# A change to a kernel

A Trainium2 kernel in raw Bass. Each change is traced through the code before it is run; then its result is given, and at the end why.

## The inputs

From the reference program:

~~~python
kernel_name = 'mk_adaln_d1_jaxref_r4_26d60f'
~~~

The reference program's inputs, by name, type and shape:

~~~text
L0_attn_X: float32 [2, 1024, 512]
L0_attn_W_in: float32 [512, 1536]
L0_attn_b_in: float32 [1536]
L0_attn_W_out: float32 [512, 512]
L0_attn_b_out: float32 [512]
L0_attn_gamma: float32 [512]
L0_attn_beta: float32 [512]
L0_ffn_gate_w: float32 [512, 8]
L0_ffn_w_gate: float32 [8, 512, 352]
L0_ffn_w_up: float32 [8, 512, 352]
L0_ffn_w_down: float32 [8, 352, 512]
L0_ffn_sw_gate: float32 [512, 704]
L0_ffn_sw_up: float32 [512, 704]
L0_ffn_sw_down: float32 [704, 512]
L0_c: float32 [2, 512]
L0_wmod: float32 [512, 3072]
~~~

## The kernel

This version passes the check below. Parts that the changes do not touch are left out, as marked.

~~~python
import numpy as np
import concourse.bass as bass
from concourse import mybir
from contextlib import ExitStack
F32, F32R, I32 = mybir.dt.float32, mybir.dt.float32r, mybir.dt.int32
ALU, ACT, AX = mybir.AluOpType, mybir.ActivationFunctionType, mybir.AxisListType
P = 128
B, S, D = 2, 1024, 512
T = B * S
NT = T // P
GT = 4
GN = GT * P
NG = T // GN
DC = D // P
ROT = D // 2
EPS = 1e-5
E, H, HS = 8, 352, 704
SM = [min(P, HS - P * m) for m in range(-(-HS // P))]
RM = [min(P, H - P * m) for m in range(-(-H // P))]
NS, NR = len(SM), len(RM)
CT = 5
CAP = CT * P
# ... lines 23 to 25 left out
HALF = CAP // 2
EW = 2 * DC * H + NR * D
MOD = ["sa", "ca", "ga", "sb", "cb", "gb"]
WEIGHTS = ["sa", "ca", "K", "V", "ga", "sb", "cb", "gb", "Q", "O"]
PIECES = [(w, h) for w in WEIGHTS for h in range(2)]
PIECES += [(w, k) for k in range(DC) for w in ("sgate", "sup")]
PIECES += [("sdown", k) for k in range(NS // 2)]
MODS = [w for w in WEIGHTS if w in MOD]
EARLY = 8
SPLITS = [p for p in PIECES if p[0] not in MOD]
def build(nc, X, W_in, b_in, W_out, b_out, gamma, beta, gate_w, w_gate, w_up, w_down,
# ... lines 37 to 39 left out
    mod_d = dram("mod_d", [B, 6 * D])
# ... lines 41 to 45 left out
    with ctx:
        ctx.enter_context(nc.allow_non_contiguous_dma(reason="vectors of a few hundred values"))
        def sem(name):
            return ctx.enter_context(nc.semaphore(name))
        def region(stack):
            return lambda name, shape, dt=F32: stack.enter_context(nc.sbuf_tensor(name, shape, dt))
        sb = region(ctx)
        with ExitStack() as r_phase:
            al = region(r_phase)
# ... lines 55 to 57 left out
        with ExitStack() as start:
            al = region(start)
            al("xt_head", [P, NG // 2, 2 * DC * GN])
            early = al("early", [P, EARLY, 2 * D])
        xt = sb("xt", [P, NG, 2, DC, GN], F32R)
        with ExitStack() as a1_phase:
            al = region(a1_phase)
            wkv = al("wkv", [P, 2, 2, DC, D], F32R)
            cos = al("cos", [P, S])
            sin = al("sin", [P, S])
            sq = al("sq", [P, 2, GN])
        with ExitStack() as r_phase:
            ew1 = region(r_phase)("ew1", [P, 2, EW], F32R)
        sgu = sb("sgu", [P, 2, 2, DC, HS], F32R)
        bc_s = sb("bc_s", [P, B, D])
        bc_c = sb("bc_c", [P, B, D])
        bc_ga = sb("bc_ga", [P, B, D])
        bc_gb = sb("bc_gb", [P, B, D])
        bout, mabs = bc_gb[:, 0, :], bc_gb[0:B, 1, :]
# ... lines 77 to 80 left out
        cT = sb("cT", [P, DC, B])
        scT = sb("scT", [P, DC, B])
# ... lines 83 to 85 left out
        a_col = sb("a_col", [P, B, 2, DC])
# ... lines 87 to 98 left out
        si = sb("si", [P, 2, CT], I32)
        wc = sb("wc", [P, 2, 2, CT])
        begin = sb("begin", [P, 5])
# ... lines 102 to 120 stand in the diff
            stage = al("stage", [P, 2, 2 * D])
            rows = al("rows", [P, GT, D])
            hx = al("hx", [P, GT, D])
        with ExitStack() as s_phase:
            al = region(s_phase)
            with ExitStack() as r_phase:
                al2 = region(r_phase)
# ... lines 128 to 132 left out
            gtS = al("gtS", [P, 2, NS, GN], F32R)
            xrow = al("xrow", [P, 2, D])
            srow = al("srow", [P, 2, D])
            with ExitStack() as routing:
                al2 = region(routing)
# ... lines 138 to 158 left out
        a1_rows = (rows, rows1)
        ygate = bc_gb
        bank = [ctx.enter_context(nc.psum_tensor(f"bank{i}", [P, GN], F32)) for i in range(8)]
        T_BANKS, KV_BANKS, NORM_BANK, W_BANK = (0, 1), (2, 3, 4, 5), 6, 7
        GATE_BANKS, UP_BANKS, DOWN_BANKS, RT_BANKS = (2, 4), (3, 5), (6, 7), (0, 1)
        Q_BANKS, Y_BANKS, T2_BANKS, LG_BANK = (2, 3, 4), (6, 7), (0, 5), 1
        consts = sem("consts")
        small_in, bias_in, table_in = sem("small_in"), sem("bias_in"), sem("table_in")
        c_in = sem("c_in")
# ... lines 168 to 174 stand in the diff
        dve_step, pool_step, act_step = sem("dve_step"), sem("pool_step"), sem("act_step")
        ve_ready, rs_ready = sem("ve_ready"), sem("rs_ready")
        h_ready, h_read, base_ready = sem("h_ready"), sem("h_read"), sem("base_ready")
        base_out = [sem(f"base_out{j}") for j in range(2 * GT)]
        xn_ready, t_mm, t_hi, t_lo = sem("xn_ready"), sem("t_mm"), sem("t_hi"), sem("t_lo")
        kv_mm, kv_copied, sq_ready, sq_mm = sem("kv_mm"), sem("kv_copied"), sem("sq_ready"), sem("sq_mm")
        v_turned, prod, nrm_ready, w_ready = sem("v_turned"), sem("prod"), sem("nrm_ready"), sem("w_ready")
        w_mm, a_done, a_ready = sem("w_mm"), sem("a_done"), sem("a_ready")
# ... lines 183 to 208 left out
        EW_PART = [(0, DC * H), (DC * H, 2 * DC * H), (2 * DC * H, EW)]
        def arrived(eng, n):
            if n < EARLY:
                return eng.wait_ge(early_in[n], 16)
            n -= EARLY
            eng.wait_ge(piece_in[n % 2], 16 * (n // 2 + 1 + (n == len(PIECES) - EARLY - 1)))
        def piece_slot(n):
            return early[:, n, :] if n < EARLY else stage[:, n % 2, :]
# ... lines 217 to 223 stand in the diff
            if w in ("sgate", "sup"):
                return [(sgu[:, part, w == "sup", h, :], src[:, 0:HS])]
            if w == "sdown":
                return [(sd[0:SM[m], part, m, :], src[0:SM[m], (m % 2) * D:(m % 2 + 1) * D]) for m in (2 * h, 2 * h + 1)]
            ks = slice(2 * h, 2 * h + 2)
            src = src.rearrange("p (k n) -> p k n", k=2)
            if w == "O":
                return [(wo[:, part, ks, :], src)]
            dst = wq[:, part, ks, :] if w == "Q" else wkv[:, part, w == "V", ks, :]
            return [(dst[:, :, 0:ROT].rearrange("p k (two f) -> p k two f", two=2),
                     src[:, :, 0:ROT].rearrange("p k (f two) -> p k two f", two=2)),
                    (dst[:, :, ROT:D], src[:, :, ROT:D])]
        block = ctx.enter_context(nc.Block())
        @block.sync
        def _(sp):
            def load_piece(n):
                if n >= EARLY + 2:
                    w, h = PIECES[n - 2]
                    if w in MOD:
                        sp.wait_ge(mod_mm, 2 * MODS.index(w) + h + 1)
                    else:
                        sp.wait_ge(lo_done, SPLITS.index(PIECES[n - 2]) + 1)
                w, h = PIECES[n]
                dst = piece_slot(n)
                arrives = early_in[n] if n < EARLY else piece_in[n % 2]
                half = slice(2 * h * P, 2 * (h + 1) * P)
                if w in ("sgate", "sup"):
                    src = (sw_gate if w == "sgate" else sw_up)[h * P:(h + 1) * P, :]
                    sp.dma_start(dst[:, 0:HS], src).then_inc(piece_in[n % 2], 16)
                    return
                if w == "sdown":
                    at = 2 * h * P
                    dst = dst.rearrange("p (k n) -> p k n", k=2)
                    if n < len(PIECES) - 1:
                        sp.dma_start(dst, sw_down[at:at + 2 * P, :].rearrange("(k p) n -> p k n", k=2))\
                            .then_inc(piece_in[n % 2], 16)
                    else:
                        sp.dma_start(dst[:, 0, :], sw_down[at:at + P, :]).then_inc(piece_in[n % 2], 16)
                        sp.dma_start(dst[0:SM[-1], 1, :], sw_down[at + P:HS, :]).then_inc(piece_in[n % 2], 16)
                    return
                dst = dst.rearrange("p (k n) -> p k n", k=2)
                if w == "O" and h == 0:
                    src = W_out[0:ROT, :].rearrange("(p k) n -> p k n", k=2)
                elif w == "O":
                    src = W_out[half, :].rearrange("(k p) n -> p k n", k=2)
                else:
                    col = D * ("Q", "K", "V").index(w) if w in "QKV" else D * MOD.index(w)
                    src = (W_in if w in "QKV" else wmod)[half, col:col + D].rearrange("(k p) n -> p k n", k=2)
                sp.dma_start(dst, src).then_inc(arrives, 16)
# ... lines 273 to 281 left out
            def store_mod(i):
                col = D * MOD.index(MODS[i])
                sp.wait_ge(mod_row, i + 1)
                sp.dma_start(mod_d[:, col:col + D], mrow[:, :]).then_inc(mod_out, 16)
            def spread_mod(i):
                w = MODS[i]
                col = D * MOD.index(w)
                sp.wait_ge(mod_out, 16 * (i + 1))
                dst = {"sa": bc_s, "ca": bc_c, "ga": bc_ga, "sb": bc_s, "cb": bc_c, "gb": bc_gb}[w]
                if w in ("sb", "cb"):
                    sp.wait_ge(h_ready, NT)
# ... lines 293 to 299 stand in the diff
                load_piece(n)
            for t in range(GT):
                load_x(t)
            for n in range(4, EARLY):
# ... lines 304 to 314 stand in the diff
                sp.dma_start(b_col[:, i, 0:2], seg[0:ROT].rearrange("(p k) -> p k", k=2)).then_inc(bias_in, 16)
                sp.dma_start(b_col[:, i, 2:4], seg[ROT:D].rearrange("(k p) -> p k", p=P)).then_inc(bias_in, 16)
            for t in range(GT, 2 * GT):
                load_x(t)
            sp.dma_start(cos[:, :], cos_t).then_inc(table_in, 16)
            sp.dma_start(sin[:, :], sin_t).then_inc(table_in, 16)
# ... lines 321 to 323 left out
            load_piece(10)
            load_piece(11)
# ... lines 326 to 329 left out
            load_piece(12)
            load_piece(13)
# ... lines 332 to 335 left out
            load_piece(14)
            load_piece(15)
# ... lines 338 to 340 left out
            load_piece(16)
            load_piece(17)
            spread_mod(3)
            spread_mod(4)
            load_piece(18)
            load_piece(19)
# ... lines 347 to 356 left out
            load_piece(20)
            load_piece(21)
            for g in range(NG):
# ... lines 360 to 363 left out
                load_piece(22 + 2 * g)
                load_piece(23 + 2 * g)
# ... lines 366 to 373 left out
            load_piece(30)
# ... lines 375 to 387 left out
            def load_expert(w, par, pieces=range(3)):
                e = w % E if isinstance(w, int) else sp.snap(w % E)
                before = None if isinstance(w, int) else [sp.snap(3 * w + q - 1) for q in range(3)]
                for q in pieces:
# ... lines 392 to 396 left out
                    if q < 2:
                        src = (w_gate, w_up)[q][bass.ds(e, 1), :, :].rearrange("e (k p) n -> p (e k) n", p=P)
                        dst = ewst[:, slot, 0:DC * H].rearrange("p (k n) -> p k n", k=DC)
                        sp.dma_start(dst, src).then_inc(ew_in[q], 16)
                    else:
                        full = H // P
                        dst = ewst[:, slot, 0:full * D].rearrange("p (k n) -> p k n", k=full)
                        src = w_down[bass.ds(e, 1), 0:full * P, :].rearrange("e (k p) n -> p (e k) n", p=P)
                        sp.dma_start(dst, src).then_inc(ew_in[q], 16)
# ... lines 406 to 412 left out
            for t in range(NT):
                if t == 2 * GT:
                    sp.wait_ge(slot_out, 16 * 2 * NT)
                    sp.dma_start(tab[:, 0:COLS, :], slot_d.rearrange("(p c) two -> p c two", p=P)).then_inc(tab_in, 16)
                    sp.wait_ge(lo_done, len(SPLITS))
# ... lines 418 to 427 left out
        def _(pool):
            steps = [0]
            def link(ins):
                steps[0] += 1
                ins.then_inc(pool_step, 1)
                pool.wait_ge(pool_step, steps[0])
# ... lines 434 to 443 left out
            def norm_power(n):
                pool.wait_ge(ve_ready, n + 1)
                pool.tensor_tensor(rs[:, :], ve[:, :], nhalf[:, 0:GT], ALU.pow).then_inc(rs_ready, 1)
            def add_bias(g, j):
# ... lines 448 to 450 left out
                pool.tensor_tensor(hb[:, j % 2, :], hx[:, j, :], bout, ALU.add).then_inc(h_read, 1)
            def finish_base(g, j):
                row = a1_rows[g % 2][:, j, :]
                pool.wait_ge(h_read, GT * g + j + 1)
                link(pool.tensor_tensor(hb[:, j % 2, :], hb[:, j % 2, :], bc_ga[:, g // (NG // B), :], ALU.mult))
                pool.tensor_tensor(row, row, hb[:, j % 2, :], ALU.add).then_inc(base_ready, 1)
            def base_start(g):
                add_bias(g, 0)
                add_bias(g, 1)
                norm_power(2 * g + 1)
            def base_rest(g):
                finish_base(g, 0)
                add_bias(g, 2)
                finish_base(g, 1)
                add_bias(g, 3)
                finish_base(g, 2)
# ... lines 467 to 500 stand in the diff
                    pool.wait_ge(h2_half, GT * g + j + 1)
                    pool.tensor_tensor(hx[:, j, :], hx[:, j, :], bc_s[:, g // 2, :], ALU.add).then_inc(h2_ready, 1)
            for j in range(GT):
                pool.wait_ge(x2_out[j], 16 * NG)
            pool.wait_ge(lo_done, len(SPLITS))
# ... lines 506 to 526 left out
            def scatter(u, par):
                pool.tensor_copy(si[:, par, :], tab[:, bass.ds(u * CT, CT), 0]).then_inc(si_ready, 1)
                pool.wait_ge(si_ready, u + 1)
                for j in range(CT):
                    pool.wait_ge(y_ready, CT * u + j + 1 + 1)
                    pool.nop(nofuse=True)
                    pool.indirect_dma_start(out=out, out_offset=bass.IndirectOffsetOnAxis(ap=si[:, par, j:j + 1], axis=0),
                                            in_=y[:, j, :], in_offset=None, compute_op=ALU.add).then_inc(y_out, 16)
# ... lines 535 to 552 left out
        def _(act):
            def split_hi(n):
                w, h = PIECES[n]
                arrived(act, n)
                for dst, src in split_views(n, 0):
                    last = nc.scalar.activation(dst, src, ACT.Copy)
                last.then_inc(hi_done, 1)
            def transposed(g):
                for k in range(DC):
# ... lines 562 to 565 left out
                    src = bank[T_BANKS[k % 2]][:, :]
                    nc.scalar.activation(atmp[:, k % 2, :], src, ACT.Identity,
                                         bias=gb_col[:, 1, k:k + 1], scale=gb_col[:, 0, k:k + 1])
                    nc.scalar.activation(xt[:, g, 0, k, :], src, ACT.Identity, bias=gb_col[:, 1, k:k + 1],
                                         scale=gb_col[:, 0, k:k + 1]).then_inc(t_hi, 1)
            def copy_kv(g, n):
# ... lines 572 to 584 stand in the diff
            act.wait_ge(c_in, 16 * B)
            nc.scalar.activation(scT[:, :, :], cT[:, :, :], ACT.Silu).then_inc(sc_ready, 1)
            for n in range(4, 8):
# ... lines 588 to 605 left out
            def scaled_q(g):
                b = g // 2
                act.wait_ge(a_ready, b + 1)
                for m in range(DC):
                    act.wait_ge(q_mm, DC * g + m + 1)
                    if g == 0:
                        act.wait_ge(t_lo, NT)
                        act.wait_ge(a_done, NT)
# ... lines 614 to 618 left out
                    src = bank[Q_BANKS[(DC * g + m) % 3]][:, :]
                    col = dict(bias=a_col[:, b, 1, m:m + 1], scale=a_col[:, b, 0, m:m + 1])
                    nc.scalar.activation(tmp[:, m, :], src, ACT.Identity, **col)
                    nc.scalar.activation(qa[:, 0, m, :], src, ACT.Identity, **col).then_inc(qa_hi, 1)
            def transposed2(g):
                for k in range(DC):
                    n = DC * g + k
                    act.wait_ge(t2_mm, n + 1)
                    src = bank[T2_BANKS[k % 2]][:, :]
# ... lines 628 to 631 left out
            def s_silu_of(g, m):
# ... lines 633 to 637 left out
                nc.scalar.activation(gbuf[n % 3][0:r, :], bank[GATE_BANKS[m % 2]][0:r, :], ACT.Silu).then_inc(s_silu, 1)
# ... lines 639 to 653 left out
            def expert_hi(w, par, q):
                lo, hi = EW_PART[q]
# ... lines 656 to 659 left out
                if q < 2:
                    nc.scalar.activation(ew[par][:, 0, lo:hi], ewst[:, slot, 0:hi - lo], ACT.Copy).then_inc(ew_hi, 1)
# ... lines 662 to 664 left out
                nc.scalar.activation(ew[par][0:RM[-1], 0, lo + full:hi], ewst[0:RM[-1], slot, full:NR * D], ACT.Copy)\
                    .then_inc(ew_hi, 1)
            def picked_hi(w, par, steps):
                for s in steps:
                    act.wait_ge(rt_mm, CT * w + s + 1)
                    src = bank[RT_BANKS[(par + s) % 2]]
                    if s < DC:
                        nc.scalar.activation(ht[par][:, 0, s, 0:GN], src[:, :], ACT.Copy).then_inc(rt_hi, 1)
# ... lines 673 to 681 left out
            def r_silu_of(u, par, c):
# ... lines 683 to 686 left out
                nc.scalar.activation(gbuf[c % 3][0:r, 0:HALF], bank[GATE_BANKS[c % 2]][0:r, 0:HALF], ACT.Silu)\
# ... lines 688 to 697 left out
            act.wait_ge(a_done, NT)
# ... lines 699 to 741 left out
        def _(dve):
            steps = [0]
            def link(ins):
                steps[0] += 1
                ins.then_inc(dve_step, 1)
                dve.wait_ge(dve_step, steps[0])
            def split_lo(n):
                i = SPLITS.index(PIECES[n])
                arrived(dve, n)
                dve.wait_ge(hi_done, i + 1)
                his = split_views(n, 0)
                for (dst, src), (hi, _) in zip(split_views(n, 1), his):
                    last = dve.tensor_tensor(dst, src, hi.bitcast(F32), ALU.subtract)
                last.then_inc(lo_done, 1)
# ... lines 756 to 762 stand in the diff
                if w in ("sa", "sb"):
                    dve.tensor_copy(row, src).then_inc(mod_row, 1)
                elif w in ("ca", "cb"):
                    dve.tensor_scalar_add(row, src, 1.0).then_inc(mod_row, 1)
                else:
                    link(dve.tensor_copy(row, src))
                    link(dve.scalar_tensor_tensor(mabs, row, -1.0, row, ALU.mult, ALU.max))
                    dve.tensor_scalar(row, row, 0.0, 2.0, ALU.is_ge, ALU.mult)
                    link(dve.tensor_scalar_max(mabs, mabs, 0.25))
                    dve.scalar_tensor_tensor(row, row, -1.0, mabs, ALU.add, ALU.mult)\
                        .then_inc(mod_row, 1)
# ... lines 774 to 781 left out
            def norm_rows(j, dst, src):
                return dve.tensor_scalar(dst[:, j, :], src[:, j, :], mv[:, j, 0:1], rs[:, j:j + 1],
                                         ALU.subtract, ALU.mult)
# ... lines 785 to 788 left out
            def first_norm(g):
                b = g // (NG // B)
                dve.wait_ge(rs_ready, 2 * g + 1)
                if g:
                    dve.wait_ge(h_read, GT * g)
                for j in range(GT):
# ... lines 795 to 801 stand in the diff
                for j in range(GT):
                    dve.tensor_tensor(hx[:, j, :], hx[:, j, :], bc_s[:, b, :], ALU.add).then_inc(h_ready, 1)
                dve.wait_ge(h_ready, GT * (g + 1))
# ... lines 805 to 811 left out
            def transposed_lo(g):
                for k in range(DC):
                    dve.wait_ge(t_hi, DC * g + k + 1)
                    dve.tensor_tensor(xt[:, g, 1, k, :], atmp[:, k % 2, :], xt[:, g, 0, k, :].bitcast(F32),
# ... lines 816 to 840 stand in the diff
            def finish_a(b):
                n = NG // B
                dve.wait_ge(a_done, DC * n * (b + 1))
# ... lines 844 to 858 stand in the diff
                    x_statistics(g + 1)
                if g:
                    sum_products(g - 1)
                if g == 2:
                    finish_a(0)
                if g + 1 < NG:
                    first_norm(g + 1)
# ... lines 866 to 871 stand in the diff
                else:
                    split_lo(16)
                    split_lo(17)
                product(g, 3)
# ... lines 876 to 878 left out
                dve.tensor_copy(nrm[:, :, :], bank[NORM_BANK][:, 0:2 * GT].rearrange("p (t k) -> p t k", k=2))\
                    .then_inc(nrm_ready, 1)
                if g < 3:
                    mod_vector(3 + g)
            sum_products(NG - 1)
            finish_a(1)
            split_lo(18)
            split_lo(19)
            def qa_lo_parts(g):
                for m in range(DC):
                    dve.wait_ge(qa_hi, DC * g + m + 1)
                    dve.tensor_tensor(qa[:, 1, m, :], tmp[:, m, :], qa[:, 0, m, :].bitcast(F32), ALU.subtract)\
                        .then_inc(qa_lo, 1)
            def residual(g):
                for j in range(GT):
                    t = GT * g + j
                    dve.wait_ge(y_mm, t + 1)
                    link(dve.tensor_tensor(ygate[:, j % 2, :], bank[Y_BANKS[t % 2]][:, :], bc_ga[:, g // (NG // B), :],
                                           ALU.mult))
                    dve.wait_ge(base_in[j], 16 * (g + 1))
                    dve.tensor_tensor(rows[:, j, :], rows[:, j, :], ygate[:, j % 2, :], ALU.add).then_inc(x2_ready, 1)
                dve.wait_ge(x2_ready, GT * (g + 1))
                statistics(rows)
            def ffn_norm(g):
# ... lines 903 to 910 left out
                for j in range(GT):
                    dve.tensor_tensor(hx[:, j, :], hx[:, j, :], bc_c[:, g // (NG // B), :], ALU.mult)\
                        .then_inc(h2_half, 1)
            def transposed2_lo(g):
                for k in range(DC):
                    dve.wait_ge(t2_hi, DC * g + k + 1)
                    dve.tensor_tensor(xt[:, g, 1, k, :], tmp[:, k, :], xt[:, g, 0, k, :].bitcast(F32),
                                      ALU.subtract).then_inc(t2_lo, 1)
            def s_mul_of(g, m):
# ... lines 920 to 922 left out
                dve.tensor_tensor(gbuf[n % 3][0:r, :], gbuf[n % 3][0:r, :], bank[UP_BANKS[m % 2]][0:r, :], ALU.mult)\
                    .then_inc(s_mul, 1)
            def s_lo_of(g, m):
# ... lines 926 to 928 left out
                dve.tensor_tensor(gtS[0:r, 1, m, :], gbuf[n % 3][0:r, :], gtS[0:r, 0, m, :].bitcast(F32), ALU.subtract)\
                    .then_inc(s_lo, 1)
            def shared(g):
                for m in range(NS):
# ... lines 933 to 935 left out
                    if g == 0 and m >= 3:
                        split_lo(25 + m)
                s_lo_of(g, NS - 1)
            def shared_rows(g, tiles=range(GT)):
                b = g // (NG // B)
                for j in tiles:
                    t = GT * g + j
                    dve.wait_ge(s_down_mm, t + 1)
                    link(dve.tensor_tensor(srow[:, t % 2, :], bank[DOWN_BANKS[t % 2]][:, :], bc_gb[:, b, :], ALU.mult))
                    dve.wait_ge(x2_in[t % 2], 16 * (t // 2 + 1))
                    dve.tensor_tensor(xrow[:, t % 2, :], xrow[:, t % 2, :], srow[:, t % 2, :], ALU.add).then_inc(s_row, 1)
            full_e = [P, NT, E]
            def gate_scores():
                dve.wait_ge(lg_mm, NG)
                link(dve.tensor_copy(lg[:, :, :], bank[LG_BANK][:, 0:NT * E].rearrange("p (t e) -> p t e", e=E)))
# ... lines 951 to 961 left out
            def second():
                top(1)
                dve.tensor_tensor(both[:, :, :], oh[:, 0, :, :], oh[:, 1, :, :], ALU.add).then_inc(both_ready, 1)
# ... lines 965 to 970 left out
            def slots():
# ... lines 972 to 977 left out
                at, step = 1, 1
                while step < NT:
                    dve.tensor_copy(upto[:, 3 - at, 0:step, :], upto[:, at, 0:step, :])
                    link(dve.tensor_tensor(upto[:, 3 - at, step:NT, :], upto[:, at, step:NT, :],
                                           upto[:, at, 0:NT - step, :], ALU.add))
                    at, step = 3 - at, 2 * step
                link(dve.tensor_reduce(cntf[:, 0:1], upto[:, at, NT - 1, :], AX.X, ALU.max))
                link(dve.tensor_single_scalar(cntf[:, 1:2], cntf[:, 0:1], float(CAP), ALU.is_gt))
                for r in range(2, ROUNDS):
                    link(dve.scalar_tensor_tensor(cntf[:, 1:2], cntf[:, 0:1], float(CAP * r), cntf[:, 1:2], ALU.is_gt, ALU.add))
                link(dve.tensor_scalar(cntf[:, 1:2], cntf[:, 1:2], E / 2, E / 2, ALU.mult, ALU.add))
                dve.tensor_copy(loops[:, :], cntf[:, 1:2]).then_inc(loops_ready, 1)
                link(dve.tensor_tensor(upto[:, 0, :, :], upto[:, at, :, :], upto[:, 0, :, :], ALU.subtract))
                link(dve.tensor_tensor(within[:, :, :], within[:, :, :], upto[:, 0, :, :], ALU.add))
                for k in range(2):
                    link(dve.tensor_tensor(upto[:, 1 + k, :, :], oh[:, k, :, :], within[:, :, :], ALU.mult))
                    link(dve.tensor_reduce(rr[:, k, :, 0], upto[:, 1 + k, :, :], AX.X, ALU.add))
# ... lines 995 to 997 left out
                for r in range(2, ROUNDS):
                    link(dve.scalar_tensor_tensor(flat(rd), flat(rr), float(CAP * r), flat(rd), ALU.is_ge, ALU.add))
                link(dve.scalar_tensor_tensor(flat(rr), flat(rd), -float(CAP), flat(rr), ALU.mult, ALU.add))
                link(dve.tensor_single_scalar(flat(qq), flat(rr), float(P), ALU.is_ge))
                for r in range(2, CT):
                    link(dve.scalar_tensor_tensor(flat(qq), flat(rr), float(P * r), flat(qq), ALU.is_ge, ALU.add))
                link(dve.scalar_tensor_tensor(flat(rr), flat(qq), -float(P), flat(rr), ALU.mult, ALU.add))
                link(dve.tensor_scalar(flat(sl), flat(ix), float(CT), float(E * CT), ALU.mult, ALU.add))
                link(dve.scalar_tensor_tensor(flat(sl), flat(rd), float(E * CT), flat(sl), ALU.mult, ALU.add))
                link(dve.tensor_tensor(flat(sl), flat(sl), flat(qq), ALU.add))
                link(dve.scalar_tensor_tensor(flat(sl), flat(rr), float(COLS), flat(sl), ALU.mult, ALU.add))
                link(dve.tensor_copy(sidx[:, :], flat(sl)))
                dve.tensor_copy(rec[:, :, :, :].bitcast(F32)[:, :, :, 1], wt[:, :, :, 0]).then_inc(slots_ready, 1)
            def columns():
# ... lines 1012 to 1014 left out
                dve.scalar_tensor_tensor(w01[:, 0, :], tab[:, :, 0], float(S), bits, ALU.is_lt, ALU.mult)
                link(dve.scalar_tensor_tensor(w01[:, 1, :], tab[:, :, 0], float(S), bits, ALU.is_ge, ALU.mult))
                dve.drain().then_inc(cols_ready, 1)
            def expert_lo(w, par, q):
                lo, hi = EW_PART[q]
                slot = (par + q) % 2
                dve.wait_ge(ew_hi, 3 * w + q + 1)
                parts = [(P, lo, hi, 0)]
                if q == 2:
                    full = H // P * D
                    parts = [(P, lo, lo + full, 0), (RM[-1], lo + full, hi, full)]
                for r, a, z, at in parts:
                    last = dve.tensor_tensor(ew[par][0:r, 1, a:z], ewst[0:r, slot, at:at + z - a],
                                             ew[par][0:r, 0, a:z].bitcast(F32), ALU.subtract)
                last.then_inc(ew_lo, 1)
            def picked_lo(w, par, steps):
                for s in steps:
                    dve.wait_ge(rt_hi, CT * w + s + 1)
                    src = bank[RT_BANKS[(par + s) % 2]][:, :]
                    at = (slice(s, s + 1), slice(0, GN)) if s < DC else (slice(0, DC), slice(GN, CAP))
                    src = src.rearrange("p (k t) -> p k t", k=1 if s < DC else DC)
                    dve.tensor_tensor(ht[par][:, 1, at[0], at[1]], src, ht[par][:, 0, at[0], at[1]].bitcast(F32),
                                      ALU.subtract).then_inc(rt_lo, 1)
            def turn_columns(w, par):
                dve.tensor_copy(wc[:, par, :, :], w01[:, :, bass.ds(w * CT, CT)]).then_inc(wc_ready, 1)
            def select_gb(u, par, j):
                dve.wait_ge(gs_ready, CT * u + j + 1)
                dve.scalar_tensor_tensor(gsel[:, j, :], bc_gb[:, 0, :], wc[:, par, 0, j:j + 1], gsel[:, j, :],
                                         ALU.mult, ALU.add).then_inc(gsel_ready, 1)
            def r_mul_of(u, c):
# ... lines 1045 to 1047 left out
                dve.tensor_tensor(gbuf[c % 3][0:r, 0:HALF], gbuf[c % 3][0:r, 0:HALF], bank[UP_BANKS[c % 2]][0:r, 0:HALF], ALU.mult)\
                    .then_inc(r_mul, 1)
            def r_lo_of(u, c):
                half, m = divmod(c, NR)
                r, at = RM[m], slice(half * HALF, (half + 1) * HALF)
                dve.wait_ge(r_hi, 2 * NR * u + c + 1)
                dve.tensor_tensor(gtR[0:r, 1, m, at], gbuf[c % 3][0:r, 0:HALF], gtR[0:r, 0, m, at].bitcast(F32), ALU.subtract)\
                    .then_inc(r_lo, 1)
            def expert_rows(u, j, par):
                dve.wait_ge(down_mm, CT * u + j + 1 + 1)
                if j == 0:
                    dve.wait_ge(gsel_ready, CT * u + CT)
                    dve.wait_ge(added, u + 1)
# ... lines 1061 to 1067 stand in the diff
                residual(g)
                if g:
                    transposed2_lo(g - 1)
                ffn_norm(g)
                if g + 1 < NG:
                    qa_lo_parts(g + 1)
# ... lines 1074 to 1080 stand in the diff
            shared(1)
            slots()
            shared_rows(1)
# ... lines 1084 to 1119 left out
        def _(pe):
            def product3(dst, a, b, first, last):
                nc.tensor.matmul(dst, a[0], b[0], start=first, stop=False)
                nc.tensor.matmul(dst, a[0], b[1], start=False, stop=False)
# ... lines 1124 to 1130 stand in the diff
                for h in range(2):
# ... lines 1132 to 1138 stand in the diff
                pe.wait_ge(xn_ready, GT * (g + 1))
                for k in range(DC):
                    n = DC * g + k
                    if n >= 2:
                        pe.wait_ge(t_hi, n - 1)
                    for j in range(GT):
                        last = nc.tensor.transpose(bank[T_BANKS[k % 2]][:, j * P:(j + 1) * P],
                                                   xn[:, j, k * P:(k + 1) * P], ident[:, :])
                    last.then_inc(t_mm, 1)
            def kv_matmul(g, n):
# ... lines 1149 to 1152 left out
                for k in range(DC):
                    if n == 0:
                        pe.wait_ge(t_lo, DC * g + k + 1)
                    last = product3(bank[KV_BANKS[n % 4]][:, :],
# ... lines 1157 to 1159 left out
            def square_sums(g, n):
# ... lines 1161 to 1164 left out
                for j in range(GT):
                    last = nc.tensor.matmul(bank[NORM_BANK][:, 2 * j + i:2 * j + i + 1], sq[:, n % 2, j * P:(j + 1) * P],
# ... lines 1167 to 1169 left out
            def spread_weights(g):
                pe.wait_ge(w_ready, g + 1)
                pe.wait_ge(mod_row, min(4 + g, 6))
                if g:
                    pe.wait_ge(a_done, DC * g)
                for j in range(GT):
                    last = nc.tensor.matmul(bank[W_BANK][:, j * P:(j + 1) * P], wtok[:, j:j + 1].to_broadcast([P, P]),
                                            ident[:, :], start=True, stop=True)
                last.then_inc(w_mm, 1)
            def q_matmul(g, chunks=range(DC)):
                for m in chunks:
# ... lines 1181 to 1183 left out
                    for k in range(DC):
                        last = product3(bank[Q_BANKS[n % 3]][:, :], [wq[:, s, k, m * P:(m + 1) * P] for s in range(2)],
                                        [xt[:, g, s, k, :] for s in range(2)], k == 0, k == DC - 1)
                    last.then_inc(q_mm, 1)
            pe.wait_ge(consts, 4)
# ... lines 1189 to 1196 stand in the diff
                    kv_matmul(g, n)
                    if n == 0 and g:
                        spread_weights(g - 1)
# ... lines 1200 to 1203 left out
                if g < 3:
                    mod_matmul(3 + g)
                if g == NG - 1:
                    pe.wait_ge(lo_done, 6)
# ... lines 1208 to 1212 left out
            pe.wait_ge(lo_done, 8)
            def shared_gate_up(g):
                for m in range(NS):
# ... lines 1216 to 1218 left out
                    for i, to in enumerate((GATE_BANKS, UP_BANKS)):
                        for k in range(DC):
                            last = product3(bank[to[m % 2]][0:r, :], [sgu[:, s, i, k, m * P:m * P + r] for s in range(2)],
                                            [xt[:, g, s, k, :] for s in range(2)], k == 0, k == DC - 1)
                    last.then_inc(s_gu_mm, 1)
            def shared_down(g, pairs=range(GT // 2)):
                for pair in pairs:
                    for chunks in (range(NS - 1), range(NS - 1, NS)):
                        for j in (2 * pair, 2 * pair + 1):
# ... lines 1228 to 1230 left out
                            for m in chunks:
# ... lines 1232 to 1234 left out
                                last = product3(bank[DOWN_BANKS[t % 2]][:, :],
# ... lines 1236 to 1239 left out
            def turn_rows(w, par, steps):
                for s in steps:
# ... lines 1242 to 1245 left out
                    for i in range(DC):
                        j, k = (i, s) if s < DC else (DC, i)
                        last = nc.tensor.transpose(bank[RT_BANKS[(par + s) % 2]][:, i * P:(i + 1) * P],
                                                   picked[:, j, k * P:(k + 1) * P], ident[:, :])
                    last.then_inc(rt_mm, 1)
            def expert_gate_up(u, par):
                for c in range(2 * NR):
                    half, m = divmod(c, NR)
                    r, at = RM[m], slice(half * HALF, (half + 1) * HALF)
# ... lines 1255 to 1258 left out
                    for i, to in enumerate((GATE_BANKS, UP_BANKS)):
                        for k in range(DC):
                            col = (i * DC + k) * H + m * P
                            last = product3(bank[to[c % 2]][0:r, 0:HALF], [ew[par][:, s, col:col + r] for s in range(2)],
                                            [ht[par][:, s, k, at] for s in range(2)], k == 0, k == DC - 1)
                    last.then_inc(gu_mm, 1)
                    turn_rows(u + 1, 1 - par, ROWS_AT[c])
            def expert_down(u, par):
                pe.wait_ge(ew_lo, 3 * u + 3)
                for j in range(CT):
# ... lines 1269 to 1273 left out
                    for m in range(NR):
                        r, col = RM[m], 2 * DC * H + m * D
                        last = product3(bank[DOWN_BANKS[(par + j) % 2]][:, :],
# ... lines 1277 to 1318 left out
            pe.wait_ge(lo_done, SPLITS.index(("sup", DC - 1)) + 1)
# ... lines 1320 to 1323 left out
            pe.wait_ge(lo_done, len(SPLITS))
# ... lines 1325 to 1373 left out
~~~

## The check

Each version is built for the chip and then run in the instruction-level simulator with its race detector on. The run must end, and the outputs must be finite and agree with the reference within bounds. A version can fail by a data race, a semaphore race, a deadlock, NaN or inf, wrong values, a read of memory that it has not written, or a refusal by the build. The simulator fills memory that was never written with NaN and refuses most reads of bytes that still belong to an earlier tile.

## Change 1, to the kernel above

~~~diff
--- before.py
+++ after.py
@@ -102,19 +102,22 @@
         with ExitStack() as a_phase:
             al = region(a_phase)
             with ExitStack() as a1_phase:
-                rows1 = region(a1_phase)("rows1", [P, GT, D])
+                al1 = region(a1_phase)
+                rows1 = al1("rows1", [P, GT, D])
+                rk = al1("rk", [P, 2, GN])
+                rv = al1("rv", [P, 2, GN])
             wq = al("wq", [P, 2, DC, D], F32R)
             with ExitStack() as a1_phase:
                 al1 = region(a1_phase)
                 xn = al1("xn", [P, GT, D])
                 hb = al1("hb", [P, 2, D])
+                v12 = al1("v12", [P, 2, GN])
             wo = al("wo", [P, 2, DC, D], F32R)
             with ExitStack() as a1_phase:
                 al1 = region(a1_phase)
                 atmp = al1("atmp", [P, 2, GN])
-                kv = al1("kv", [P, 5, GN])
-                rk = al1("rk", [P, 2, GN])
-                rv = al1("rv", [P, 2, GN])
+                kt = al1("kt", [P, 2, DC, GN])
+                v03 = al1("v03", [P, GN])
                 mrow = al1("mrow", [B, D])
             qa = al("qa", [P, 2, DC, GN], F32R)
             tmp = al("tmp", [P, DC, GN])
@@ -168,7 +171,8 @@
         sc_ready = sem("sc_ready")
         early_in = [sem(f"early_in{i}") for i in range(EARLY)]
         piece_in = [sem(f"piece_in{i}") for i in range(2)]
-        mod_mm, mod_row, mod_out, bc_in = sem("mod_mm"), sem("mod_row"), sem("mod_out"), sem("bc_in")
+        mod_mm, mod_row, mod_out = sem("mod_mm"), sem("mod_row"), sem("mod_out")
+        bc_in = [sem(f"bc_in{i}") for i in range(len(MODS))]
         bout_in = sem("bout_in")
         hi_done, lo_done = sem("hi_done"), sem("lo_done")
         x_in = [sem(f"x_in{j}") for j in range(2 * GT)]
@@ -217,7 +221,10 @@
         def tile_rows(ap, t):
             return ap[t * P:(t + 1) * P, :]
         KV_ORDER = [(0, 0), (0, 1), (1, 0), (1, 1), (0, 2), (1, 2), (0, 3), (1, 3)]
-        KV_SLOT = [0, 1, 2, 3, 2, 3, 4, 3]
+        def kv_slot(g, i, m):
+            if i == 0:
+                return kt[:, g % 2, m, :]
+            return v12[:, m - 1, :] if m in (1, 2) else v03[:, :]
         def split_views(n, part):
             w, h = PIECES[n]
             src = piece_slot(n)
@@ -293,7 +300,7 @@
                 if w == "gb":
                     sp.wait_ge(h_read, NT)
                     sp.wait_ge(x2_ready, NT)
-                sp.dma_start(dst[:, :, :], mod_d[:, col:col + D].partition_broadcast(P)).then_inc(bc_in, 16)
+                sp.dma_start(dst[:, :, :], mod_d[:, col:col + D].partition_broadcast(P)).then_inc(bc_in[i], 16)
             for b in range(B):
                 sp.dma_start(cT[:, :, b], c[b, :].rearrange("(k p) -> p k", p=P)).then_inc(c_in, 16)
             for n in range(4):
@@ -304,11 +311,11 @@
                 load_piece(n)
             sp.dma_start(gb_col[:, 0, :], gamma.rearrange("(k p) -> p k", p=P)).then_inc(small_in, 16)
             sp.dma_start(gb_col[:, 1, :], beta.rearrange("(k p) -> p k", p=P)).then_inc(small_in, 16)
+            load_piece(8)
+            load_piece(9)
             for i in range(2):
                 store_mod(i)
                 spread_mod(i)
-            load_piece(8)
-            load_piece(9)
             sp.dma_start(bout, b_out.partition_broadcast(P)).then_inc(bout_in, 16)
             for i, part in enumerate((1, 2, 0)):
                 seg = b_in[part * D:(part + 1) * D]
@@ -467,34 +474,48 @@
                 finish_base(g, 3)
             def turn_v(g):
                 at = slice((g * GN) % S, (g * GN) % S + GN)
+                even, odd = kv_slot(g, 1, 0), kv_slot(g, 1, 1)
                 pool.wait_ge(kv_copied, 8 * g + 4)
-                pool.tensor_tensor(rv[:, 0, :], kv[:, 2, :], cos[:, at], ALU.mult)
-                link(pool.tensor_tensor(rv[:, 1, :], kv[:, 3, :], sin[:, at], ALU.mult))
-                pool.tensor_tensor(kv[:, 2, :], kv[:, 2, :], sin[:, at], ALU.mult)
-                link(pool.tensor_tensor(kv[:, 3, :], kv[:, 3, :], cos[:, at], ALU.mult))
-                link(pool.tensor_tensor(kv[:, 3, :], kv[:, 2, :], kv[:, 3, :], ALU.add))
-                pool.tensor_tensor(kv[:, 2, :], rv[:, 0, :], rv[:, 1, :], ALU.subtract).then_inc(v_turned, 1)
+                pool.tensor_tensor(rv[:, 0, :], even, cos[:, at], ALU.mult)
+                link(pool.tensor_tensor(rv[:, 1, :], odd, sin[:, at], ALU.mult))
+                pool.tensor_tensor(even, even, sin[:, at], ALU.mult)
+                link(pool.tensor_tensor(odd, odd, cos[:, at], ALU.mult))
+                link(pool.tensor_tensor(odd, even, odd, ALU.add))
+                pool.tensor_tensor(even, rv[:, 0, :], rv[:, 1, :], ALU.subtract).then_inc(v_turned, 1)
             def token_weights(g):
                 pool.wait_ge(nrm_ready, g + 1)
                 if g:
                     pool.wait_ge(w_mm, g)
                 link(pool.tensor_tensor(rnm[:, :, :], nrm[:, :, :], nhalf[:, :].rearrange("p (t k) -> p t k", k=2), ALU.pow))
                 pool.tensor_tensor(wtok[:, :], rnm[:, :, 0], rnm[:, :, 1], ALU.mult).then_inc(w_ready, 1)
+            def split_kv_lo(n):
+                arrived(pool, n)
+                pool.wait_ge(hi_done, SPLITS.index(PIECES[n]) + 1)
+                for (dst, src), (hi, _) in zip(split_views(n, 1), split_views(n, 0)):
+                    last = pool.tensor_tensor(dst, src, hi.bitcast(F32), ALU.subtract)
+                last.then_inc(lo_done, 1)
             norm_power(0)
+            split_kv_lo(4)
+            split_kv_lo(5)
             pool.wait_ge(bout_in, 16)
             base_start(0)
-            pool.wait_ge(bc_in, 16 * 3)
+            split_kv_lo(6)
+            split_kv_lo(7)
+            norm_power(2)
+            pool.wait_ge(bc_in[2], 16)
             base_rest(0)
             pool.wait_ge(table_in, 16 * 3)
             for g in range(NG):
                 if g + 1 < NG:
-                    norm_power(2 * g + 2)
+                    if g:
+                        norm_power(2 * g + 2)
                     base_start(g + 1)
                 turn_v(g)
                 if g + 1 < NG:
                     base_rest(g + 1)
                 token_weights(g)
-            pool.wait_ge(bc_in, 16 * 5)
+            pool.wait_ge(bc_in[3], 16)
+            pool.wait_ge(bc_in[4], 16)
             for g in range(NG):
                 norm_power(2 * NG + g)
                 for j in range(GT):
@@ -572,13 +593,13 @@
                 i, m = KV_ORDER[n]
                 N = 8 * g + n
                 act.wait_ge(kv_mm, N + 1)
-                if n < 4 and g:
-                    act.wait_ge(a_done, DC * g)
-                if n >= 4:
-                    act.wait_ge(prod, DC * g + (1, 2, 2, 3)[n - 4])
+                if i == 0 and g >= 2:
+                    act.wait_ge(a_done, DC * (g - 1))
+                if i and (g or m == 3):
+                    act.wait_ge(prod, DC * g + (0, -2, -1, 1)[m])
                 bias = b_col[:, i, m:m + 1]
                 src = bank[KV_BANKS[n % 4]][:, :]
-                nc.scalar.activation(kv[:, KV_SLOT[n], :], src, ACT.Identity, bias=bias).then_inc(kv_copied, 1)
+                nc.scalar.activation(kv_slot(g, i, m), src, ACT.Identity, bias=bias).then_inc(kv_copied, 1)
                 if N >= 2:
                     act.wait_ge(sq_mm, N - 1)
                 nc.scalar.activation(sq[:, n % 2, :], src, ACT.Square, bias=bias).then_inc(sq_ready, 1)
@@ -756,7 +777,7 @@
             def mod_vector(i):
                 w = MODS[i]
                 row = mrow[:, :]
-                src = bank[W_BANK][0:B, :]
+                src = bank[NORM_BANK if i == 1 else W_BANK][0:B, :]
                 dve.wait_ge(mod_mm, 2 * i + 2)
                 if i:
                     dve.wait_ge(mod_out, 16 * i)
@@ -795,7 +816,8 @@
                     last = norm_rows(j, hx, a1_rows[g % 2])
                 link(last)
                 if g == 0:
-                    dve.wait_ge(bc_in, 16 * 2)
+                    dve.wait_ge(bc_in[0], 16)
+                    dve.wait_ge(bc_in[1], 16)
                 for j in range(GT):
                     last = dve.tensor_tensor(hx[:, j, :], hx[:, j, :], bc_c[:, b, :], ALU.mult)
                 link(last)
@@ -816,25 +838,26 @@
                                       ALU.subtract).then_inc(t_lo, 1)
             def turn_k(g):
                 at = slice((g * GN) % S, (g * GN) % S + GN)
+                even, odd = kv_slot(g, 0, 0), kv_slot(g, 0, 1)
                 dve.wait_ge(kv_copied, 8 * g + 2)
-                dve.tensor_tensor(rk[:, 0, :], kv[:, 0, :], cos[:, at], ALU.mult)
-                link(dve.tensor_tensor(rk[:, 1, :], kv[:, 1, :], sin[:, at], ALU.mult))
-                dve.tensor_tensor(kv[:, 0, :], kv[:, 0, :], sin[:, at], ALU.mult)
-                link(dve.tensor_tensor(kv[:, 1, :], kv[:, 1, :], cos[:, at], ALU.mult))
-                link(dve.tensor_tensor(kv[:, 1, :], kv[:, 0, :], kv[:, 1, :], ALU.add))
-                link(dve.tensor_tensor(kv[:, 0, :], rk[:, 0, :], rk[:, 1, :], ALU.subtract))
-                dve.wait_ge(v_turned, g + 1)
-                dve.tensor_tensor(kv[:, 0, :], kv[:, 0, :], kv[:, 2, :], ALU.mult).then_inc(prod, 1)
-                dve.tensor_tensor(kv[:, 1, :], kv[:, 1, :], kv[:, 3, :], ALU.mult).then_inc(prod, 1)
+                dve.tensor_tensor(rk[:, 0, :], even, cos[:, at], ALU.mult)
+                link(dve.tensor_tensor(rk[:, 1, :], odd, sin[:, at], ALU.mult))
+                dve.tensor_tensor(even, even, sin[:, at], ALU.mult)
+                link(dve.tensor_tensor(odd, odd, cos[:, at], ALU.mult))
+                link(dve.tensor_tensor(odd, even, odd, ALU.add))
+                link(dve.tensor_tensor(even, rk[:, 0, :], rk[:, 1, :], ALU.subtract))
             def product(g, m):
-                dve.wait_ge(kv_copied, 8 * g + 2 * m + 2)
-                s = (0, 0, 2, 4)[m]
-                dve.tensor_tensor(kv[:, s, :], kv[:, s, :], kv[:, 3, :], ALU.mult).then_inc(prod, 1)
+                if m < 2:
+                    dve.wait_ge(v_turned, g + 1)
+                else:
+                    dve.wait_ge(kv_copied, 8 * g + 2 * m + 2)
+                k = kv_slot(g, 0, m)
+                dve.tensor_tensor(k, k, kv_slot(g, 1, m), ALU.mult).then_inc(prod, 1)
             def sum_products(g):
                 dve.wait_ge(w_mm, g + 1)
                 dve.wait_ge(prod, DC * (g + 1))
                 for m in range(DC):
-                    weighted = kv[:, (0, 1, 2, 4)[m], :]
+                    weighted = kv_slot(g, 0, m)
                     dve.tensor_tensor_reduce(out=weighted, in0=weighted,
                                              in1=bank[W_BANK][:, :], scale=1.0, scalar=0.0, op0=ALU.mult,
                                              op1=ALU.add, accum_out=a_part[:, g, m:m + 1]).then_inc(a_done, 1)
@@ -844,15 +867,14 @@
                 link(dve.tensor_tensor(a_col[:, b, 0, :], a_part[:, n * b, :], a_part[:, n * b + 1, :], ALU.add))
                 link(dve.tensor_scalar(a_col[:, b, 0, :], a_col[:, b, 0, :], 0.5, 0.5, ALU.mult, ALU.add))
                 dve.tensor_tensor(a_col[:, b, 1, :], a_col[:, b, 0, :], b_col[:, 2, :], ALU.mult).then_inc(a_ready, 1)
+            mod_vector(0)
             x_statistics(0)
-            mod_vector(0)
             mod_vector(1)
-            for n in range(4, 8):
-                split_lo(n)
+            mod_vector(2)
             first_norm(0)
             second_norm(0)
             transposed_lo(0)
-            mod_vector(2)
+            dve.wait_ge(lo_done, 4)
             dve.wait_ge(table_in, 16 * 3)
             for g in range(NG):
                 if g + 1 < NG:
@@ -866,6 +888,8 @@
                 turn_k(g)
                 if g + 1 < NG:
                     second_norm(g + 1)
+                product(g, 0)
+                product(g, 1)
                 product(g, 2)
                 if g + 1 < NG:
                     transposed_lo(g + 1)
@@ -1061,7 +1085,8 @@
                 dve.tensor_tensor(y[:, j, :], bank[DOWN_BANKS[(par + j) % 2]][:, :], gsel[:, j, :], ALU.mult)\
                     .then_inc(y_ready, 1)
             qa_lo_parts(0)
-            dve.wait_ge(bc_in, 16 * 5)
+            dve.wait_ge(bc_in[3], 16)
+            dve.wait_ge(bc_in[4], 16)
             for g in range(NG):
                 for n in range(20 + 2 * g, 22 + 2 * g):
                     split_lo(n)
@@ -1074,7 +1099,7 @@
             shared(0)
             transposed2_lo(NG - 1)
             gate_scores()
-            dve.wait_ge(bc_in, 16 * 6)
+            dve.wait_ge(bc_in[5], 16)
             first()
             shared_rows(0)
             second()
@@ -1124,7 +1149,7 @@
                 return nc.tensor.matmul(dst, a[1], b[0], start=False, stop=last)
             def mod_matmul(i):
                 w = MODS[i]
-                if i:
+                if i >= 2:
                     pe.wait_ge(mod_row, i)
                 if i > 3:
                     pe.wait_ge(a_done, DC * (i - 3))
@@ -1132,7 +1157,7 @@
                     n = PIECES.index((w, h))
                     arrived(pe, n)
                     for k in range(2):
-                        last = nc.tensor.matmul(bank[W_BANK][0:B, :], scT[:, 2 * h + k, :], piece_slot(n)[:, k * D:(k + 1) * D],
+                        last = nc.tensor.matmul(bank[NORM_BANK if i == 1 else W_BANK][0:B, :], scT[:, 2 * h + k, :], piece_slot(n)[:, k * D:(k + 1) * D],
                                                 start=h + k == 0, stop=h + k == 2)
                     last.then_inc(mod_mm, 1)
             def transposes(g):
@@ -1189,8 +1214,8 @@
             pe.wait_ge(sc_ready, 1)
             mod_matmul(0)
             mod_matmul(1)
+            mod_matmul(2)
             transposes(0)
-            mod_matmul(2)
             pe.wait_ge(lo_done, 4)
             for g in range(NG):
                 for n in range(8):
~~~

### Trace

1. Hunks in order:
   - SBUF layout: `rk`, `rv` move beside `rows1` under `wq`; new `v12` sits beside `xn`, `hb` under `wo`; `kt`, `v03` replace `kv` under `qa`/`tmp`.
   - `bc_in` becomes six semaphores.
   - `kv_slot` replaces `KV_SLOT`.
   - `spread_mod` increments `bc_in[i]`.
   - Pieces 8 and 9 load before `store_mod(0)`.
   - Pool: `turn_v` uses `v03`, `v12`; new `split_kv_lo` for pieces 4 to 7; `norm_power(2)` moves earlier; `bc_in` waits are split.
   - ACT: the waits in `copy_kv` change.
   - DVE: `mod_vector` reads NORM_BANK (6) for i=1; the prologue is reordered; `turn_k` loses its products, and `product` covers m=0..3.
   - PE: `mod_matmul(1)` uses bank 6 without a `mod_row` wait; `mod_matmul(2)` precedes `transposes(0)`.

2. Layout, in fp32 elements per partition.
   - `rows1` 2048 + `rk` 1024 + `rv` 1024 = 4096 = `wq`.
   - `xn` 2048 + `hb` 1024 + `v12` 1024 = 4096 = `wo`.
   - `atmp` 1024 + `kt` 4096 + `v03` 512 + `mrow` 512 = 6144 = `qa` 4096 + `tmp` 2048. The old third group was 1024+2560+1024+1024+512 = 6144.
   
   No group exceeds its overlay, and `mrow` keeps offset 5632.

3. Does a Q weight overwrite live `rk` or `rv`? `wq` part 0 (hi) covers elements 0..2047, exactly `rows1` as before. Part 1 (lo) is written by DVE: `split_lo(16)` lands on `rk`, `split_lo(17)` on `rv`. Both run at g=3 after products 0 to 2. The last `rk` read is `link(dve.tensor_tensor(even, rk...))`, already waited. The last `rv` read increments `v_turned` to 4, and `product(3, 0)` waits `v_turned >= 4` earlier on DVE. Both overwrites are ordered.

4. `wo` part 1: piece 18 covers `hb` as before, piece 19 covers `v12`. The last `v12` readers are `product(3,1)` and `product(3,2)`. `sum_products(3)` waits `prod >= 16` before `split_lo(19)`. For `qa`/`tmp`, `scaled_q(0)` waits `t_lo` 16 and `a_done` 16, after the last touch of `kt` and `v03`.

5. `kt` reuse. ACT at g=2 overwrites `kt[0]` after `a_done >= 4`, which is `sum_products(0)`; at g=3 it waits 8, which is `sum_products(1)`. g=0 and g=1 use fresh halves. The formula matches the two-deep buffer.

6. V slots. The offsets `(0, -2, -1, 1)[m]` are added to 4g, and products run in order 0,1,2,3.
   - m=0 reuses `v03` after `product(g-1,3)`, count 4g.
   - m=1 reuses `v12[0]` after `product(g-1,1)`, count 4g-2.
   - m=2 reuses `v12[1]` after `product(g-1,2)`, count 4g-1.
   - m=3 reuses `v03` after `product(g,0)`, count 4g+1.
   
   At g=0 only m=3 waits, for 1. At g=3 the thresholds are 12, 10, 11, 13. `product(g,0)` follows `v_turned`, so Pool is finished with `v03` too. All four counts agree.

7. Are product inputs ready? For m=0,1, `turn_k` links its results and `v_turned` covers Pool's linked odd half and final even half. For m=2, `kv_copied >= 8g+6` covers n=4 and n=5. For m=3, 8g+8 covers n=6 and n=7.

8. Could postponed products 0 and 1 deadlock? They now follow `second_norm(g+1)`. ACT n=7 waits for 4g+1, where it formerly waited for product m=2, itself after `second_norm`. The n=2 wait on the previous group's last product is weaker than the old `a_done` DC*g. `product(g,2)` needs only n<=5, before the ACT wait. No cycle appears.

9. Modulation start-up. PE runs `mod_matmul(0)` into bank 7 and `mod_matmul(1)` into bank 6, so DVE may read 7 during the write of 6. `mod_matmul(2)` waits `mod_row >= 2`: banks 7 and 6 have both been read. `square_sums` later reuses bank 6 behind that wait on PE. `spread_weights(0)` waits `mod_row` 4, and `mod_matmul(3)` waits 3. No collision found.

10. Can SP block `mod_matmul(2)`? It needs pieces 8 and 9 (`ga`). `if n >= EARLY + 2` starts at 10, so both issue unconditionally before `store_mod(0)`; `arrived` waits for 16 on `piece_in[0]` and `piece_in[1]`. `mod_vector(1)` needs `mod_out` 16 from `store_mod(0)`, which needs only `mod_row` 1; `mod_vector(2)` needs 32 from `store_mod(1)`. That chain advances.

11. `lo_done` now has two incrementing engines. Pool gives 1..4 for pieces 4..7 in order; DVE first increments at piece 16, after `dve.wait_ge(lo_done, 4)`. PE's 4 is therefore met by Pool alone, and its 6 needs Pool's four and DVE's first two. The increments are ordered.

12. `split_kv_lo` data: it waits for the piece and for `hi_done` 1..4. The operands are SBUF, which GpSimd can access, and the access shapes are those DVE used. The second tensor_tensor has the same core-to-partition mapping as the first; the Trainium skill's GPSIMD page warns of reads of partitions another core wrote, which does not occur here. `early` lies on `xt` groups 2 and 3; PE waits `lo_done` 4 before `transposes(2)`, and ACT writes there only after that PE work.

13. Pool order. `norm_power(0)` needs `x_statistics(0)`. `base_start(0)` needs `first_norm(0)` and bout, with `norm_power(1)` inside. Splits 6 and 7 precede `norm_power(2)`, which waits `ve_ready` 3 from `x_statistics(1)`. DVE reaches that after `lo_done` 4, already supplied. `first_norm(1)` waits `h_read` 4, supplied by `base_rest(0)` after `norm_power(2)`, while DVE has already issued the statistics. At g=0 `if g:` skips the duplicate. Calls stay 0,1,2,3,... on `rs`.

14. DVE no longer waits for ga's spread directly, though `residual` reads `bc_ga`. Is it unordered? Pool waits `bc_in[2]` and later increments `v_turned`, on which DVE waits in every group, so the DMA is ordered transitively. `bc_s` and `bc_c` are covered by `bc_in[0]`, `[1]`, then `[3]`, `[4]`; `bc_gb` by `bc_in[5]`. The body of `second_norm` and the waits of `add_bias` are left out.

15. The riskiest new access is DVE's piece-17 low part over Pool's `rv`, closed by `dve.wait_ge(v_turned, g + 1)`. The other delicate point, shared `lo_done`, is closed by `dve.wait_ge(lo_done, 4)`. No fault was found, so the forecast is that the version passes.

Verdict before the run: it passes the check (chance of passing: 84 in 100).

### Result

The version passed the check.

## Why change 1 passed

A near version failed with a semaphore race:

~~~text
SemaphoreRace: SP (I-95) increments semaphore 119:bc_in from 32 to 48 and is not ordered after DVE (I-1903)'s wait for it >= 32, which can be met by SP (I-73) (incremented it to 16), SP (I-77) (incremented it to 32) and also by SP (I-77) (incremented it to 32) and this update: on hardware the wait may pass after either.
~~~

From that version to this one:

~~~diff
--- before.py
+++ after.py
@@ -172,5 +172,6 @@
         early_in = [sem(f"early_in{i}") for i in range(EARLY)]
         piece_in = [sem(f"piece_in{i}") for i in range(2)]
-        mod_mm, mod_row, mod_out, bc_in = sem("mod_mm"), sem("mod_row"), sem("mod_out"), sem("bc_in")
+        mod_mm, mod_row, mod_out = sem("mod_mm"), sem("mod_row"), sem("mod_out")
+        bc_in = [sem(f"bc_in{i}") for i in range(len(MODS))]
         bout_in = sem("bout_in")
         hi_done, lo_done = sem("hi_done"), sem("lo_done")
@@ -300,5 +301,5 @@
                     sp.wait_ge(h_read, NT)
                     sp.wait_ge(x2_ready, NT)
-                sp.dma_start(dst[:, :, :], mod_d[:, col:col + D].partition_broadcast(P)).then_inc(bc_in, 16)
+                sp.dma_start(dst[:, :, :], mod_d[:, col:col + D].partition_broadcast(P)).then_inc(bc_in[i], 16)
             for b in range(B):
                 sp.dma_start(cT[:, :, b], c[b, :].rearrange("(k p) -> p k", p=P)).then_inc(c_in, 16)
@@ -502,5 +503,5 @@
             split_kv_lo(7)
             norm_power(2)
-            pool.wait_ge(bc_in, 16 * 3)
+            pool.wait_ge(bc_in[2], 16)
             base_rest(0)
             pool.wait_ge(table_in, 16 * 3)
@@ -514,5 +515,6 @@
                     base_rest(g + 1)
                 token_weights(g)
-            pool.wait_ge(bc_in, 16 * 5)
+            pool.wait_ge(bc_in[3], 16)
+            pool.wait_ge(bc_in[4], 16)
             for g in range(NG):
                 norm_power(2 * NG + g)
@@ -815,5 +817,6 @@
                 link(last)
                 if g == 0:
-                    dve.wait_ge(bc_in, 16 * 2)
+                    dve.wait_ge(bc_in[0], 16)
+                    dve.wait_ge(bc_in[1], 16)
                 for j in range(GT):
                     last = dve.tensor_tensor(hx[:, j, :], hx[:, j, :], bc_c[:, b, :], ALU.mult)
@@ -1083,5 +1086,6 @@
                     .then_inc(y_ready, 1)
             qa_lo_parts(0)
-            dve.wait_ge(bc_in, 16 * 5)
+            dve.wait_ge(bc_in[3], 16)
+            dve.wait_ge(bc_in[4], 16)
             for g in range(NG):
                 for n in range(20 + 2 * g, 22 + 2 * g):
@@ -1096,5 +1100,5 @@
             transposed2_lo(NG - 1)
             gate_scores()
-            dve.wait_ge(bc_in, 16 * 6)
+            dve.wait_ge(bc_in[5], 16)
             first()
             shared_rows(0)
~~~

The easiest place to break was `first_norm(0)`. This change puts `mod_vector(2)` before `first_norm(0)` on DVE and `mod_matmul(2)` before `transposes(0)` on PE. `mod_row` can therefore reach 3, and SP can store and spread `ga`, before DVE reaches its wait for the `sa` and `ca` rows. `spread_mod` waits on `mod_out`, never on an earlier spread.

With one counter, the near version's message shows the effect: SP (I-95) raises `bc_in` from 32 to 48, unordered after DVE (I-1903)'s wait for 32. That is likely the spread of `ga` against `dve.wait_ge(bc_in, 16 * 2)`.

The starting kernel had the same counter. There `mod_vector(2)` stood after `transposed_lo(0)`, and `sp.wait_ge(mod_row, i + 1)` held SP back until DVE had passed the wait.

Here `.then_inc(bc_in[i], 16)` gives each spread its own semaphore, and DVE waits for `bc_in[0]` and `bc_in[1]` at 16 each, so the third spread can satisfy neither. The deciding rule comes from the message: a wait must not be meetable by a further increment that is ordered neither after the wait nor after the increments it counts. The Trainium skill's "DMA: Bandwidth & Descriptors" page gives the chip's reason: a later DMA's per-engine increments can fill the count before an earlier one has landed. The chip was not run.

The trace in hindsight. The forecast was right. Step 14 comes nearest to deciding the case: it lists `bc_in[0]`, `[1]`, then `[3]`, `[4]` and `[5]`, and orders `bc_ga` through `v_turned`. It never asks why one counter would fail once `mod_vector(2)` moves, so the real risk is closed without being named; step 15 ranks `rv` and `lo_done` as the delicate places instead. Step 9 leans on the left-out PE lines that call `square_sums`; its matmul into `bank[NORM_BANK]` is printed. Step 13 leans on the left-out code that raises `ve_ready` for `norm_power(1)`, and on left-out SP lines for the spread behind `bc_in[2]`. For the simulator, the result settles the deadlock doubts of steps 8, 10 and 13, the overlays of steps 3 and 4, and the two incrementing engines of step 11.

To carry over. When a change lets the producer of a later DMA run before a consumer's wait on a counter shared by several DMAs, check whether that DMA's increment is still ordered after the wait, or after the increments that the wait counts; otherwise restore that order or, as here, give each DMA its own semaphore.
